# A change to a kernel

A Trainium2 kernel in raw Bass. Each change is traced through the code before it is run; then its result is given, and at the end why.

## The inputs

The reference program's inputs, by name, type and shape:

~~~text
x: float32 [2, 512, 128]
ctx_1024: float32 [2, 154, 128]
mask_BxSxS2_bk0: bool [2, 512, 154]
L0_xattn_Wq: float32 [128, 128]
L0_xattn_bq: float32 [128]
L0_xattn_Wk: float32 [128, 128]
L0_xattn_bk: float32 [128]
L0_xattn_Wv: float32 [128, 128]
L0_xattn_bv: float32 [128]
L0_xattn_Wo: float32 [128, 128]
L0_xattn_bo: float32 [128]
L0_ffn_gate_w: float32 [8, 128]
L0_ffn_ln_w: float32 [128]
L0_ffn_ln_b: float32 [128]
L0_ffn_fc1s: float32 [8, 512, 128]
L0_ffn_b1s: float32 [8, 512]
L0_ffn_fc2s: float32 [8, 128, 512]
L0_ffn_b2s: float32 [8, 128]
L1_xattn_W_attn: float32 [128, 256]
L1_ffn_Wr: float32 [128, 32]
L1_ffn_br: float32 [32]
L1_ffn_Wg_s: float32 [128, 64]
L1_ffn_bg_s: float32 [64]
L1_ffn_Wu_s: float32 [128, 64]
L1_ffn_bu_s: float32 [64]
L1_ffn_Wd_s: float32 [64, 128]
L1_ffn_bd_s: float32 [128]
L1_ffn_Wg: float32 [32, 128, 64]
L1_ffn_bg: float32 [32, 64]
L1_ffn_Wu: float32 [32, 128, 64]
L1_ffn_bu: float32 [32, 64]
L1_ffn_Wd: float32 [32, 64, 128]
L1_ffn_bd: float32 [32, 128]
~~~

## The kernel

This version passes the check below. Parts that the changes do not touch are left out, as marked.

~~~python
from contextlib import ExitStack
import numpy as np
import concourse.bass as bass
from concourse import mybir
P = 128
D = 128
B, S = 2, 512
T = B * S // P
TB = T // B
SK = 154
SH = SK // 2
HEADS, DH = 16, 8
# ... lines 13 to 18 left out
COMBOS = 2 * B
# ... lines 20 to 22 left out
QUADS = 2 * COMBOS
# ... lines 24 to 51 left out
VGROUPS = ((0, 4), (4, HBLK))
# ... lines 53 to 65 left out
def maxes(cc, part):
    return part + 1 if cc == 0 else 2 + PARTS * (cc - 1) + part + 1
# ... lines 68 to 76 left out
def build(nc, x_d, ctx2_d, mask_d, watt_d, pack_d, rows_d, gate_d, fc1_d, fc2_d, wout_d, wr_d, rec_d,
          bd_d, out_d):
    with ExitStack() as ctx:
# ... lines 80 to 96 left out
        bank = ctx.enter_context(nc.psum_tensor("bank", [P, 8, 512], F32))
# ... lines 98 to 159 left out
        osb = sb("osb", [P, S])
# ... lines 161 to 188 left out
        esel = osb[:, :].bitcast(BF16)
# ... lines 190 to 202 left out
        mT_psum mT_ready score_psum exp_done pv_done osb_ready aq_psum att_ready at_psum attT_ready proj_psum xbo_ready
        pad_zero ones_ready sm_filled x1_ready x1T_psum x1T_ready logit_psum lgsub_ready lgexp_ready sc_ready screp_ready srep_psum srep_ready
# ... lines 205 to 213 left out
        Z = {n: sem(n) for n in names}
# ... lines 215 to 257 left out
        def _(pool):
# ... lines 259 to 314 left out
            pool.wait_ge(Z["pv_done"], len(ROUNDS) * COMBOS)
# ... lines 316 to 343 left out
            for _ in ("x2", "x3"):
                rsqrt(shifts=True)
                rsqrt()
            for n in range(SPLITS, PAIRS):
                split(n)
        @block.vector
        def _(dve):
            chain = [0]
            def link(ins):
                chain[0] += 1
                ins.then_inc(Z["dve_chain"], 1)
                dve.wait_ge(Z["dve_chain"], chain[0])
            norms = [0]
            def measure(src, t0, twice=False):
                h = norms[0] % 2
                norms[0] += 1
                for i in range(TB):
                    ins = dve.bn_stats(stats[:, h, i, :], src[:, t0 + i, :])
                link(ins)
                return aggregate(norms[0], twice)
            def aggregate(n, twice=False):
                h = (n - 1) % 2
                for i in range(TB):
                    ins = dve.bn_aggr(mv[:, h, i, :], stats[:, h, i, :])
                link(ins)
                dve.tensor_scalar(negmean[:, h], mv[:, h, :, 0], -1.0, None, ALU.mult)
                dve.tensor_scalar_add(vareps[:, h], mv[:, h, :, 1], EPS).then_inc(Z["var_ready"], 1)
                if twice:
                    dve.tensor_scalar(vtwice[:, h], mv[:, h, :, 1], 1.0 + EPS, EPS * EPS, ALU.mult, ALU.add)\
                        .then_inc(Z["twice_var"], 1)
                return n
            def center(n, src, dst, t0, done):
                h = (n - 1) % 2
                dve.wait_ge(Z["rstd_ready"], n)
                for i in range(TB):
                    dve.tensor_scalar(dst[:, t0 + i, :], src[:, t0 + i, :], mv[:, h, i, 0:1], rstd[:, h, i:i + 1],
                                      ALU.subtract, ALU.mult).then_inc(Z[done], 1)
            def norm(src, dst, t0, done):
                center(measure(src, t0), src, dst, t0, done)
            dve.wait_ge(L["x0"], 16)
            norm(x, xn, 0, "xn_ready")
            dve.wait_ge(L["pack"], 16)
            def k_lo(g):
                dve.wait_ge(Z["khi_ready"], g + 1)
                low = kh[2 * QW:3 * QW, g, :, :].rearrange("p b k -> p (b k)")
                dve.scalar_tensor_tensor(low, keys_bank(g)[2 * QW:3 * QW, :], const("bk")[2 * QW:3 * QW, g:g + 1], f32(low),
                                         ALU.add, ALU.subtract).then_inc(Z["klo_ready"], 1)
            def q_lo(cc):
                dve.wait_ge(Z["qhi_ready"], cc + 1)
                low = qs[QW:2 * QW, cc % QSLOTS, :]
                dve.scalar_tensor_tensor(low, bank[QW:2 * QW, 6, :], const("bq")[QW:2 * QW, cc % 4:cc % 4 + 1], f32(low),
                                         ALU.add, ALU.subtract).then_inc(Z["qlo_ready"], 1)
            def maxima(cc, part):
                at = cc // 2 % 2 * TB
                dve.wait_ge(Z["rough_done"], maxes(cc, part))
                if cc == 0:
                    dst = smax[:, 2 * part:2 * part + 2, 0:HQ]
                    src = flat[:, 3 * 512 * part:3 * 512 * part + 2 * HALF].rearrange("p (t h k) -> p t h k", t=2, h=HQ)
                else:
                    pair, kind = divmod(part, 3)
                    at, h0 = at + 2 * pair, cc % 2 * QW
                    if kind < 2:
                        dst = smax[:, at + kind, h0:h0 + 3]
                        src = bank[:, kind, 0:3 * SK].rearrange("p (h k) -> p h k", h=3)
                    else:
                        dst = smax[:, at:at + 2, h0 + 3]
                        src = bank[:, 2, 0:2 * SK].rearrange("p (t k) -> p t k", t=2)
                dve.tensor_reduce(dst, src, AX.X, ALU.max).then_inc(Z["max_done"], 1)
            def normalise(c, part=None):
                g = c % 2
                dve.wait_ge(Z["aq_psum"], c + 1 + (part or 0))
# ... lines 415 to 421 stand in the diff
                dve.tensor_tensor(to, turned_[:, :, 0:2 * DH].rearrange("p n (h d) -> p n h d", h=2),
                                  rden[:, 4 * i0:4 * i1, :, None].broadcast_to([P, n, 2, DH]), ALU.mult)\
                    .then_inc(Z["att_ready"], 1)
            def residual(b, c0=0, c1=S):
                dve.wait_ge(Z["proj_psum"], b + 1 + (c0 > 0))
                dve.wait_ge(Z["xbo_ready"], 1)
                v = x1[:, b * TB:(b + 1) * TB, :].rearrange("p t d -> p (t d)")[:, c0:c1]
                dve.tensor_tensor(v, bank[:, 4 if c0 else 6 + b, c0:c1], v, ALU.add).then_inc(Z["x1_ready"], 1)
            k_lo(0)
            dve.wait_ge(Z["klo_ready"], 1)
            dve.wait_ge(Z["pad_zero"], 3)
            dve.tensor_tensor(*expansion(0)).then_inc(Z["k_first"], 1)
            k_lo(1)
            def logit_bank(b):
                return bank[:, (2, 6)[b], 0:TB * E0].rearrange("p (t e) -> p t e", t=TB)
            def gate_shift(b, n):
                ts, h = slice(b * TB, (b + 1) * TB), (n - 1) % 2
                link(dve.tensor_tensor(lg[:, ts], mv[:, h, :, 0, None].broadcast_to([P, TB, E0]),
                                       gsum[:, None, :].broadcast_to([P, TB, E0]), ALU.mult))
                dve.wait_ge(Z["logit_psum"], b + 1)
                link(dve.tensor_tensor(lg[:, ts], logit_bank(b), lg[:, ts], ALU.add))
                dve.wait_ge(Z["rstd_ready"], n)
                link(dve.tensor_tensor(lg[:, ts], lg[:, ts], rstd[:, h, :, None].broadcast_to([P, TB, E0]), ALU.mult))
                link(dve.tensor_reduce(small[:, 0, ts], lg[:, ts], AX.X, ALU.max))
                dve.tensor_tensor(lg[:, ts], lg[:, ts], small[:, 0, ts, None].broadcast_to([P, TB, E0]), ALU.subtract)\
                    .then_inc(Z["lgsub_ready"], 1)
            def gate_scores(b):
                ts = slice(b * TB, (b + 1) * TB)
                dve.wait_ge(Z["lgexp_ready"], b + 1)
                link(dve.tensor_reduce(small[:, 1, ts], lg[:, ts], AX.X, ALU.add))
                link(dve.reciprocal(small[:, 2, ts], small[:, 1, ts]))
                dve.tensor_tensor(sc[:, ts], lg[:, ts], small[:, 2, ts, None].broadcast_to([P, TB, E0]), ALU.mult)\
                    .then_inc(Z["sc_ready"], 1)
                dve.wait_ge(Z["sc_ready"], b + 1)
                dve.tensor_copy(screp[:, ts], sc[:, ts, :, None].broadcast_to([P, TB, E0, P // E0]))\
                    .then_inc(Z["screp_ready"], 1)
            q_lo(0)
            k_lo(2)
            maxima(0, 0)
            maxima(0, 1)
            k_lo(3)
            q_lo(1)
            dve.wait_ge(L["x1"], 16)
            second = measure(x, TB)
            maxima(1, 0)
            q_lo(2)
            maxima(1, 1)
            maxima(1, 2)
            maxima(1, 3)
            center(second, x, xn, TB, "xn_ready")
            maxima(1, 4)
            maxima(1, 5)
            maxima(2, 0)
            maxima(2, 1)
            maxima(2, 2)
            q_lo(3)
            maxima(2, 3)
            maxima(2, 4)
            maxima(2, 5)
            maxima(3, 0)
            maxima(3, 1)
            maxima(3, 2)
            q_lo(4)
            maxima(3, 3)
            maxima(3, 4)
            maxima(3, 5)
            maxima(4, 0)
            maxima(4, 1)
            q_lo(5)
            maxima(4, 2)
            maxima(4, 3)
            maxima(4, 4)
            maxima(4, 5)
            maxima(5, 0)
            maxima(5, 1)
            maxima(5, 2)
            maxima(5, 3)
            q_lo(6)
            maxima(5, 4)
            maxima(5, 5)
            maxima(6, 0)
            q_lo(7)
            maxima(6, 1)
            maxima(6, 2)
            normalise(0)
            maxima(6, 3)
            maxima(6, 4)
            maxima(6, 5)
            maxima(7, 0)
            maxima(7, 1)
            maxima(7, 2)
            maxima(7, 3)
            maxima(7, 4)
            normalise(1)
            maxima(7, 5)
            dve.wait_ge(L["mask"], 16)
            dve.tensor_scalar(keep[:, :, :], mask[:, :, :], 0.0, None, ALU.is_equal).then_inc(Z["keep_ready"], 1)
            dve.wait_ge(L["late"], 48)
            dve.tensor_copy(trib[:, :], const("tri")).then_inc(Z["consts_ready"], 1)
            dve.tensor_copy(groupb[:, :], const("group")).then_inc(Z["consts_ready"], 1)
            residual(0)
# ... lines 523 to 533 stand in the diff
                residual(1, a * S // 2, (a + 1) * S // 2)
                dve.wait_ge(Z["x1_ready"], 2 + a)
                for i in (2 * a, 2 * a + 1):
# ... lines 537 to 542 stand in the diff
            for k, shift in enumerate(SHIFTS):
                dve.tensor_scalar(junk[:, :], srep[:, :], const("cand0") if k == 0 else cand[:, :].bitcast(F32),
                                  0.0, ALU.is_ge, ALU.add, accum_out=count[:, :]).then_inc(Z["count_ready"], 1)
                dve.wait_ge(Z["count_ready"], k + 1)
                dve.tensor_scalar(okb[:, :], count[:, :], CAP - 0.5, None, ALU.is_ge).then_inc(Z["ok_ready"], 1)
                jg = const("jg")[:, k:k + 1] if k <= EXACT else None
                if 1 <= k < EXACT:
                    link(dve.tensor_scalar(base[:, :], cand[:, :], jg, None, ALU.add))
                elif k == EXACT:
                    dve.tensor_scalar(prefix[:, :], cand[:, :], jg, None, ALU.add).then_inc(Z["prefix_ready"], 1)
                dve.wait_ge(Z["nok_psum"], k + 1)
                nok = bank[:, 7, 0:1]
                if k < EXACT:
                    dve.tensor_scalar(cand[:, :], nok, float(1 << shift), base[:, :] if k else const("jf")[:, 0:1],
                                      ALU.mult, ALU.add).then_inc(Z["cand_ready"], 1)
                    dve.wait_ge(Z["cand_ready"], k + 1)
                    continue
                last = k + 1 == len(SHIFTS)
                if not last:
                    dve.tensor_scalar(delta[:, 0:1], nok, float(1 << shift), const("jf")[:, k:k + 1], ALU.mult, ALU.add)\
                        .then_inc(Z["delta_ready"], 1)
                dve.tensor_scalar(delta[:, 1:2], nok, -1.0, float(1 << shift), ALU.add, ALU.mult)\
                    .then_inc(Z["delta_ready"], 1)
                dve.wait_ge(Z["delta_ready"], 2 * (k - EXACT) + (1 if last else 2))
                dve.wait_ge(Z["prefix_ready"], k - EXACT + 1)
                if not last:
                    dve.tensor_tensor(cand[:, :], prefix[:, :], delta[:, 0:1], ALU.bitwise_or)\
                        .then_inc(Z["cand_ready"], 1)
                dve.tensor_tensor(prefix[:, :], prefix[:, :], delta[:, 1:2], ALU.bitwise_or)\
                    .then_inc(Z["prefix_ready"], 1)
                if not last:
                    dve.wait_ge(Z["cand_ready"], k + 1)
            dve.wait_ge(Z["thr_psum"], 1)
            link(dve.tensor_copy(thr[:, :], bank[:, 6, 0:P].rearrange("p (e j) -> p e j", e=E0)[:, :, 0]))
            tb = thr[:, None, :].broadcast_to([P, T, E0])
            dve.tensor_tensor(gteq[:, 0], sc[:, :, :], tb, ALU.is_gt).then_inc(Z["gteq_ready"], 1)
            dve.tensor_tensor(gteq[:, 1], sc[:, :, :], tb, ALU.is_equal).then_inc(Z["gteq_ready"], 1)
            dve.wait_ge(Z["pre_psum"], 2)
            upto = bank[:, 6, 0:T * E0].rearrange("p (t e) -> p t e", t=T)
            link(dve.scalar_tensor_tensor(work[:, 0], upto, float(CAP), gteq[:, 1], ALU.is_lt, ALU.mult))
            link(dve.tensor_tensor(work[:, 1], work[:, 0], gteq[:, 0], ALU.add))
            dve.wait_ge(Z["pre_ready"], 1)
            link(dve.scalar_tensor_tensor(work[:, 2], upto, float(CAP), pre[:, :, :], ALU.min, ALU.add))
            dve.scalar_tensor_tensor(slot[:, :, :], work[:, 2], -NOSLOT, work[:, 1], ALU.add, ALU.mult)\
                .then_inc(Z["slot_ready"], 1)
            dve.wait_ge(Z["slot_ready"], 1)
            def picks(g, t):
                n = E0 // 2
                dve.tensor_tensor(pick[:, t, g * n:(g + 1) * n, :], const("iota")[:, None, :].broadcast_to([P, n, P]),
                                  slot[:, t, g * n:(g + 1) * n, None].broadcast_to([P, n, P]), ALU.is_equal)\
                    .then_inc(Z["pick_ready"], 1)
            def picks_turned(e):
                for b in range(B):
                    if b and e >= 2:
                        low_out(e - 2)
                    dve.wait_ge(Z["slotb_psum"], 2 * e + b + 1)
                    dve.tensor_scalar(pickT[:, e, b * S:(b + 1) * S], bank[:, 5, :], const("row"), None, ALU.is_equal)\
                        .then_inc(Z["pickT_ready"], 1)
            def slot_scores(g):
                dve.wait_ge(Z["w_psum"], g + 1)
                n = E0 // 2
                dve.tensor_copy(wslot[:, g * n:(g + 1) * n], bank[:, 1, 0:n]).then_inc(Z["w_ready"], 1)
            def low_out(e):
                dve.wait_ge(Z["ohi_ready"], e + 1)
                dve.scalar_tensor_tensor(olo[:, e, :], bank[:, 4, 0:D], wslot[:, e:e + 1], f32(ohi[:, e, :]),
                                         ALU.mult, ALU.subtract).then_inc(Z["olo_ready"], 1)
            for t in range(T):
                picks(0, t)
            for e in range(E0):
                picks_turned(e)
                if e in (1, E0 // 2):
                    slot_scores(2 * e // E0)
# ... lines 615 to 726 left out
        def _(act):
# ... lines 728 to 746 left out
            def values(b, r):
                if b and r == 0:
                    act.wait_ge(Z["vaug_ready"], 4 * b)
                i0, i1 = VGROUPS[r]
                act.wait_ge(Z["v_psum"], 2 * b + r + 1)
                act.copy(vraw[:, i0:i1, :].rearrange("p i d -> p (i d)"), bank[:, 6, 0:(i1 - i0) * P])\
# ... lines 753 to 761 left out
            def outputs(c, c0=0, c1=S):
# ... lines 763 to 765 left out
                act.copy(osb[:, c0:c1], bank[:, 5, c0:c1]).then_inc(Z["osb_ready"], 1)
# ... lines 767 to 770 left out
            def gate_input(b):
                act.wait_ge(Z["x1T_psum"], b + 1)
                act.copy(xnT[:, b * S:(b + 1) * S], bank[:, b, :]).then_inc(Z["x1T_ready"], 1)
            def gate_exp(b):
                act.wait_ge(Z["lgsub_ready"], b + 1)
                v = lg[:, b * TB:(b + 1) * TB, :]
                act.activation(v, v, ACT.Exp).then_inc(Z["lgexp_ready"], 1)
# ... lines 778 to 789 left out
                act.wait_ge(Z["score_psum"], n + 1)
                if n >= RING:
                    cm, im = divmod(n - RING, NBLK)
                    act.wait_ge(Z["pv_done"], len(ROUNDS) * cm + ROUND_OF[ORDER[cm][im]] + 1)
                act.activation(pT[:, n % RING, :], bank[:, 3 + n % 2, :], ACT.Exp, scale=float(DH) ** -0.5)\
                    .then_inc(Z["exp_done"], 1)
            keys(3)
            queries(1)
            act.wait_ge(L["late"], 48)
            indicators(act.copy, 0)
            minus_max(0)
            queries(2)
            exponents(0, 0)
            exponents(0, 1)
            values(0, 0)
            exponents(0, 2)
            values(0, 1)
            exponents(0, 3)
            turned(1)
            exponents(0, 4)
            minus_max(1)
            queries(3)
            exponents(0, 5)
            exponents(0, 6)
            exponents(0, 7)
            queries(4)
            exponents(0, 8)
            queries(5)
            exponents(0, 9)
            minus_max(2)
            minus_max(3)
            exponents(1, 0)
            exponents(1, 1)
            exponents(1, 2)
            exponents(1, 3)
            exponents(1, 4)
            outputs(0)
            queries(6)
            exponents(1, 5)
            exponents(1, 6)
            exponents(1, 7)
            exponents(1, 8)
            minus_max(4)
            minus_max(5)
            queries(7)
            exponents(1, 9)
            exponents(2, 0)
            exponents(2, 1)
            exponents(2, 2)
            values(1, 0)
            outputs(1)
            exponents(2, 3)
            exponents(2, 4)
            values(1, 1)
            exponents(2, 5)
            exponents(2, 6)
            exponents(2, 7)
            exponents(2, 8)
            minus_max(6)
            minus_max(7)
            exponents(2, 9)
            exponents(3, 0)
            with_bias(0)
            exponents(3, 1)
            exponents(3, 2)
            exponents(3, 3)
            outputs(2)
            exponents(3, 4)
            exponents(3, 5)
            exponents(3, 6)
            exponents(3, 7)
# ... lines 861 to 873 stand in the diff
                act.wait_ge(Z["twice_ready"], 2 * b + 2)
                act.wait_ge(Z["x1_ready"], 1 + 2 * b)
                center(x1, xn, b * TB, b, "yh_ready", rtwice, shtwice)
            act.wait_ge(Z["cw_psum"], 1)
            act.copy(cwa[:, :, :].rearrange("p b d -> p (b d)"), bank[0:SH, 0, 0:B * D])
            act.copy(cwb[:, :, :].rearrange("p b d -> p (b d)"), bank[0:SH, 0, B * D:2 * B * D])\
                .then_inc(Z["cw_ready"], 1)
            act.wait_ge(Z["yh_ready"], T)
            act.copy(yhi[:, :, :], xn[:, :, :]).then_inc(Z["yhi_ready"], 1)
            act.wait_ge(Z["sc_ready"], 2)
            act.copy(schl[:, :, 0:E0], sc[:, :, :]).then_inc(Z["schi_ready"], 1)
            act.copy(esel[:, :].rearrange("p (e j) -> p e j", e=E0), ident[:, 0:E0, None].broadcast_to([P, E0, P]))\
                .then_inc(Z["esel_ready"], 1)
            for b in range(B):
                act.wait_ge(Z["shift_ready"], 2 * b + 2)
                center(x1, res, b * TB, b, "res_ready", rplus, shift)
            act.wait_ge(Z["warm_done"], 1)
            act.activation(warm[:, :], neghalf[:, 0:1], ACT.Gelu_apprx_tanh).then_inc(Z["warm_done"], 1)
            act.wait_ge(Z["pre_psum"], 1)
            act.copy(pre[:, :, :].rearrange("p t e -> p (t e)"), bank[:, 7, 0:T * E0]).then_inc(Z["pre_ready"], 1)
            for b in range(B):
                act.wait_ge(Z["slotT_psum"], b + 1)
                if b == 0:
                    act.wait_ge(Z["cleared"], 2)
                act.copy(slotT[0:E0, b * S:(b + 1) * S], bank[0:E0, 6 + b, :]).then_inc(Z["slotT_ready"], 1)
            def gathered(g):
                act.wait_ge(Z["gath_psum"], g + 1)
                for c0, c1 in ((0, P), (P, S)):
                    act.activation(ygT[:, g * S + c0:g * S + c1], bank[:, 0, c0:c1], ACT.Identity, bias=const("ln_b"),
                                   scale=const("ln_w")).then_inc(Z["ygT_ready"], 1)
            def gathered_scores(g):
                cs = slice(g * S, (g + 1) * S)
                act.wait_ge(Z["wrow_psum"], g + 1)
                act.copy(wrow[:, cs], bank[0:2 * E0, 1, :]).then_inc(Z["wrow_ready"], 1)
            def high_out(e):
                act.wait_ge(Z["fc2_psum"], e + 1)
                act.wait_ge(Z["w_ready"], 1 + 2 * e // E0)
                act.activation(ohi[:, e, :], bank[:, 4, 0:D], ACT.Copy, scale=wslot[:, e:e + 1])\
                    .then_inc(Z["ohi_ready"], 1)
            gathered(0)
            for e in range(E0):
                if e >= 2:
                    high_out(e - 2)
                act.wait_ge(Z["fc1_psum"], e + 1)
                for f in range(FT):
                    act.activation(hid[:, e % 2, f, :], bank[:, 2 + e % 2, f * P:(f + 1) * P], ACT.Gelu_apprx_tanh,
                                   bias=b1[:, e, f:f + 1]).then_inc(Z["hid_ready"], 1)
                if e == 0:
                    gathered_scores(0)
                if e == 3:
                    gathered(1)
                    gathered_scores(1)
            high_out(E0 - 2)
            high_out(E0 - 1)
            for b in range(B):
                act.wait_ge(Z["scat_psum"], b + 1)
                act.copy(xnT[:, b * S:(b + 1) * S], bank[:, 6 + b, :]).then_inc(Z["scT_ready"], 1)
            act.wait_ge(Z["shift_ready"], 5)
            center(x2, xn, 0, 0, "y2a_ready")
            for b in range(B):
                act.wait_ge(Z["y2T_psum"], b + 1)
                act.copy(xnT[:, b * S:(b + 1) * S], bank[:, 6 + b, :]).then_inc(Z["y2T_ready"], 1)
            def exponents(b, i0, i1):
                act.wait_ge(Z["negmax_ready"], b + 1)
                for t in range(b * TB + i0, b * TB + i1):
                    act.activation(sm[:, t, :], sm[:, t, :], ACT.Exp, bias=negmax[:, t:t + 1],
                                   accum_out=ssum[:, t:t + 1]).then_inc(Z["p1_ready"], 1)
            def turned_exponents(b):
                act.wait_ge(Z["p1T_psum"], b + 1)
                act.copy(pTa[:, b, :], bank[0:SH, b, :]).then_inc(Z["p1T_ready"], 1)
                act.copy(pTb[:, b, :], bank[0:SH, 3 + 2 * b, :]).then_inc(Z["p1T_ready"], 1)
# ... lines 945 to 999 left out
        def _(pe):
            def turn(dst, src, n=P):
                return pe.transpose(dst, src, ident[0:n, 0:n])
            def idle_work(n, to):
                moving = pack[:, PACK["tri"][0]:PACK["group"][1]].bitcast(BF16)
                for _ in range(n):
                    pe.matmul(bank[:, to, :], onesb[:, :], moving, start=True, stop=True)
# ... lines 1007 to 1015 left out
            def early_work(n, to):
                for _ in range(n):
                    pe.matmul(bank[:, to, :], onesb[:, :], onesb[:, None, :].broadcast_to([P, 4, P]), start=True, stop=True)
            pe.wait_ge(Z["consts_ready"], 3)
            early_work(14, 7)
# ... lines 1021 to 1030 left out
            def turned(b):
                take6(Z["xnT_ready"], b + 1)
                pe.wait_ge(Z["xn_ready"], TB * (b + 1))
                for i in range(TB):
                    ins = turn(bank[:, 6, i * P:(i + 1) * P], xn[:, b * TB + i, :])
# ... lines 1036 to 1044 left out
            def values(b, r):
# ... lines 1046 to 1048 left out
                i0, i1 = VGROUPS[r]
                for i in range(i0, i1):
                    o = (P * i) % SK
                    ins = pe.matmul(bank[:, 6, (i - i0) * D:(i - i0 + 1) * D], ctx2[:, b, o:o + P], wv,
                                    start=True, stop=True)
                ins.then_inc(Z["v_psum"], 1)
            def rough(cc, part):
                def one(to, t, k0, k1):
                    return pe.matmul(to, qs[0:3 * QW, cc % QSLOTS, t * P:(t + 1) * P], ks[0:3 * QW, cc, k0:k1],
                                     start=True, stop=True)
                if part == 0:
                    pe.wait_ge(Z["qlo_ready"], cc + 1)
                    pe.wait_ge(*((Z["expanded"], cc) if cc else (Z["k_first"], 1)))
                if cc == 0:
                    if part:
                        pe.wait_ge(Z["klo_ready"], 2)
                        pe.wait_ge(Z["gsum_ready"], 1)
                    for t, parts in ((0, ((0, 512), (512, HALF))), (1, ((HALF, 1024), (1024, 2 * HALF)))):
                        for k0, k1 in parts:
                            ins = one(flat[:, 3 * 512 * part + k0:3 * 512 * part + k1], 2 * part + t,
                                      k0 - t * HALF, k1 - t * HALF)
                else:
                    before = maxes(cc, part - 3) if part > 2 else maxes(cc - 1, part + 3) if cc > 1 else maxes(0, 1)
                    pe.wait_ge(Z["max_done"], before)
                    pair, kind = divmod(part, 3)
                    if kind < 2:
                        ins = one(bank[:, kind, 0:3 * SK], 2 * pair + kind, 0, 3 * SK)
                    else:
                        for t in range(2):
                            ins = one(bank[:, 2, t * SK:(t + 1) * SK], 2 * pair + t, 3 * SK, HALF)
                ins.then_inc(Z["rough_done"], 1)
            def maxima(cc, both=False):
                take7(Z["mT_ready"], cc + 1 + both)
                pe.wait_ge(Z["max_done"], maxes(cc + both, PARTS - 1 if cc else 1))
                q0, q1 = (0, QW + HQ) if both else (cc % 2 * QW, cc % 2 * QW + HQ)
                for i in range(TB):
                    ins = turn(bank[0:q1 - q0, 7, i * P:(i + 1) * P], smax[:, cc // 2 % 2 * TB + i, q0:q1])
                ins.then_inc(Z["mT_psum"], 1)
            def scores(c, i):
                n = c * NBLK + i
                q, j = divmod(ORDER[c][i], HBLK)
                cc = 2 * c + q
                if n >= 2:
                    pe.wait_ge(Z["exp_done"], n - 1)
                if all(blk // HBLK != q for blk in ORDER[c][:i]):
                    pe.wait_ge(Z["mT_ready"], cc + 1)
                    pe.wait_ge(Z["qlo_ready"], cc + 1)
                    pe.wait_ge(*((Z["expanded"], cc) if cc else (Z["k_first"], 1)))
                pe.matmul(bank[:, 3 + n % 2, :], ks[0:KQ, cc, j * P:(j + 1) * P], qs[0:KQ, cc % QSLOTS, :],
                          start=True, stop=True).then_inc(Z["score_psum"], 1)
            def attend(c, r):
                b, g = c // 2, c % 2
                if r == 0:
                    pe.wait_ge(Z["vaug_ready"], 4 * (b + 1))
                    pe.wait_ge(Z["ones_ready"], b + 1)
                    if c:
                        pe.wait_ge(Z["osb_ready"], c)
                pe.wait_ge(Z["exp_done"], c * NBLK + max(ORDER[c].index(blk) for _, _, blk in ROUNDS[r]) + 1)
                for j, s, blk in ROUNDS[r]:
                    at = ORDER[c].index(blk)
                    ins = pe.matmul(bank[32 * j:32 * j + 32, 5, :], vaug[:, b, g, 3 * j + s, :],
                                    pT[:, (c * NBLK + at) % RING, :], start=(r == 0), stop=(r == len(ROUNDS) - 1))
                ins.then_inc(Z["pv_done"], 1)
            def out_turned(c):
                take7(Z["att_ready"], c + 1)
                pe.wait_ge(Z["osb_ready"], c + 1)
                for i in range(TB):
                    ins = turn(bank[:, 7, i * P:(i + 1) * P], osb[:, i * P:(i + 1) * P])
                ins.then_inc(Z["aq_psum"], 1)
            def back_turned(b):
                take6(Z["attT_ready"], b + 1)
                pe.wait_ge(Z["att_ready"], 2 * (b + 1))
                for i in range(TB):
                    ins = turn(bank[:, 6, i * P:(i + 1) * P], att[:, i * P:(i + 1) * P])
                ins.then_inc(Z["at_psum"], 1)
# ... lines 1124 to 1134 stand in the diff
                for i in (2 * part, 2 * part + 1):
                    ins = turn(bank[:, part, i * P:(i + 1) * P], att[:, i * P:(i + 1) * P])
                ins.then_inc(Z["at_psum"], 1)
            def project(b):
                if b == 0:
                    take6(Z["x1_ready"], 1)
                else:
                    pe.wait_ge(Z["mT_ready"], QUADS)
                    pe.wait_ge(Z["att_ready"], COMBOS - 1)
                for i in range(TB):
                    half = b and i >= TB // 2
                    pe.wait_ge(Z["attT_ready"], b + 1 + half)
                    ins = pe.matmul(bank[:, 4 if half else 6 + b, i * P:(i + 1) * P], attT[:, i * P:(i + 1) * P],
                                    wo, start=True, stop=True)
                    if i == TB - 1 or (b and i == TB // 2 - 1):
                        ins.then_inc(Z["proj_psum"], 1)
            def gate_turn(b):
                for i in range(TB):
                    pe.wait_ge(Z["x1_ready"], 1 if b == 0 else 2 + 2 * i // TB)
                    ins = turn(bank[:, b, i * P:(i + 1) * P], x1[:, b * TB + i, :])
                ins.then_inc(Z["x1T_psum"], 1)
            def logits(b):
                pe.wait_ge(L["gate"], 16)
                pe.wait_ge(Z["x1T_ready"], b + 1)
                for i in range(TB):
                    t = b * TB + i
                    ins = pe.matmul(bank[:, (2, 6)[b], i * E0:(i + 1) * E0], xnT[:, t * P:(t + 1) * P], gate[:, :],
                                    start=True, stop=True)
                ins.then_inc(Z["logit_psum"], 1)
            def score_rows(b):
                pe.wait_ge(Z["screp_ready"], b + 1)
                for i in range(TB):
                    ins = turn(bank[:, 3 + b, i * P:(i + 1) * P], screp[:, b * TB + i].rearrange("p e j -> p (e j)"))
                ins.then_inc(Z["srep_psum"], 1)
            turned(0)
            early_work(2, 7)
            queries(0)
            keys(2)
            pe.wait_ge(L["gate"], 16)
            pe.matmul(bank[:, 5, 0:E0], neghalf[:, 0:1].broadcast_to([P, P]), gate[:, :], start=True, stop=True)\
                .then_inc(Z["gsum_psum"], 1)
            early_work(4, 0)
            rough(0, 0)
            keys(3)
            rough(0, 1)
            queries(1)
            pe.wait_ge(Z["max_done"], 1)
            early_work(4, 0)
            maxima(0)
            queries(2)
            rough(1, 0)
            rough(1, 1)
            scores(0, 0)
            rough(1, 2)
            rough(1, 3)
            scores(0, 1)
            scores(0, 2)
            values(0, 0)
            rough(1, 4)
            rough(1, 5)
            scores(0, 3)
            values(0, 1)
            rough(2, 0)
            scores(0, 4)
            turned(1)
            rough(2, 1)
            maxima(1)
            queries(3)
            rough(2, 2)
            scores(0, 5)
            rough(2, 3)
# ... lines 1206 to 1227 left out
            scores(1, 0)
            scores(1, 1)
            attend(0, 2)
            scores(1, 2)
            rough(4, 5)
            scores(1, 3)
            rough(5, 0)
            rough(5, 1)
            scores(1, 4)
            queries(6)
            scores(1, 5)
            rough(5, 2)
            scores(1, 6)
            rough(5, 3)
            rough(5, 4)
            attend(1, 0)
            scores(1, 7)
            scores(1, 8)
            rough(5, 5)
            queries(7)
            maxima(4, both=True)
            attend(1, 1)
            rough(6, 0)
            rough(6, 1)
            scores(1, 9)
            rough(6, 2)
            scores(2, 0)
            out_turned(0)
            rough(6, 3)
            scores(2, 1)
            scores(2, 2)
            rough(6, 4)
            values(1, 0)
            rough(6, 5)
            attend(1, 2)
            rough(7, 0)
            scores(2, 3)
            scores(2, 4)
            rough(7, 1)
            values(1, 1)
            rough(7, 2)
            scores(2, 5)
            rough(7, 3)
            rough(7, 4)
            scores(2, 6)
            out_turned(1)
            scores(2, 7)
            rough(7, 5)
            scores(2, 8)
            attend(2, 0)
            maxima(6, both=True)
            scores(2, 9)
            attend(2, 1)
            scores(3, 0)
            back_turned(0)
            scores(3, 1)
            scores(3, 2)
            attend(2, 2)
            scores(3, 3)
            project(0)
            scores(3, 4)
            scores(3, 5)
            attend(3, 0)
            scores(3, 6)
            out_turned(2)
            scores(3, 7)
            scores(3, 8)
            gate_turn(0)
            scores(3, 9)
            attend(3, 1)
            attend(3, 2)
            logits(0)
# ... lines 1300 to 1311 stand in the diff
            pe.wait_ge(L["wout"], 16)
            for b in range(B):
                pe.matmul(bank[0:SH, 0, b * D:(b + 1) * D], ctx2[:, b, 0:SH], wout[:, 0, :], start=True, stop=True)
                ins = pe.matmul(bank[0:SH, 0, (B + b) * D:(B + b + 1) * D], ctx2[:, b, SH:SK], wout[:, 0, :],
                                start=True, stop=True)
            ins.then_inc(Z["cw_psum"], 1)
            pe.wait_ge(Z["consts_ready"], 6)
            pe.wait_ge(Z["x1_ready"], 3)
            for k in range(len(SHIFTS)):
                pe.wait_ge(Z["ok_ready"], k + 1)
                if 1 <= k <= EXACT:
                    pe.wait_ge(Z["cand_ready"], k)
                elif k:
                    pe.wait_ge(Z["delta_ready"], 2 * (k - EXACT))
                pe.matmul(bank[:, 7, 0:1], groupb[:, :], okb[:, :], start=True, stop=True).then_inc(Z["nok_psum"], 1)
                if k + 1 < len(SHIFTS):
                    idle_work(5, 5)
            pe.wait_ge(Z["prefix_ready"], len(SHIFTS) - EXACT + 1)
            turn(bank[:, 6, 0:P], prefix[:, :].bitcast(F32).broadcast_to([P, P])).then_inc(Z["thr_psum"], 1)
            pe.wait_ge(Z["gteq_ready"], 2)
            upto = bank[:, 6, 0:T * E0].rearrange("p (t e) -> p t e", t=T)
            less = bank[:, 7, 0:T * E0].rearrange("p (t e) -> p t e", t=T)
            pe.matmul(bank[:, 7, 0:T * E0], trib[:, :], gteq[:, 0].rearrange("p t e -> p (t e)"), start=True, stop=False)
            for t in range(T):
                ins = pe.matmul(less[:, 0:t + 1, :], minusb[:, :], gteq[:, 0, t, None, :].broadcast_to([P, t + 1, E0]),
                                start=False, stop=(t == T - 1))
            ins.then_inc(Z["pre_psum"], 1)
            pe.matmul(bank[:, 6, 0:T * E0], trib[:, :], gteq[:, 1].rearrange("p t e -> p (t e)"), start=True, stop=False)
            for t in range(T - 1):
                n = T - 1 - t
                pe.matmul(upto[:, t + 1:, :], onesb[:, :], gteq[:, 1, t, None, :].broadcast_to([P, n, E0]),
                          start=False, stop=False)
            for t in range(T):
                ins = pe.matmul(upto, onesb[:, :], gteq[:, 0, t, None, :].broadcast_to([P, T, E0]),
                                start=False, stop=(t == T - 1))
            ins.then_inc(Z["pre_psum"], 1)
            idle_work(6, 5)
            pe.wait_ge(L["fc1"], 16)
            pe.wait_ge(L["fc2"], 16)
            pe.wait_ge(L["rows"], 16)
            pe.wait_ge(Z["slot_ready"], 1)
            for b in range(B):
                for i in range(TB):
                    ins = turn(bank[0:E0, 6 + b, i * P:(i + 1) * P], slot[:, b * TB + i, :])
                ins.then_inc(Z["slotT_psum"], 1)
            pe.wait_ge(Z["ylo_ready"], 1)
            pe.wait_ge(Z["sclo_ready"], 1)
            def gather(g, t0, t1):
                n = E0 // 2
                if g and t0 == 0 and t1:
                    pe.wait_ge(Z["ygT_ready"], 2 * g)
                for t in range(t0, t1):
                    pe.wait_ge(Z["pick_ready"], T * g + t + 1)
                    to = pick[:, t, g * n:(g + 1) * n, :].rearrange("p e s -> p (e s)")
                    pe.matmul(bank[:, 0, :], yhi[:, t, :], to, start=(t == 0), stop=False)
                    ins = pe.matmul(bank[:, 0, :], ylo[:, t, :], to, start=False, stop=(t == T - 1))
                    if t == T - 1:
                        ins.then_inc(Z["gath_psum"], 1)
            def gather_scores(g):
                n = E0 // 2
                if g:
                    pe.wait_ge(Z["w_ready"], g)
                for t in range(T):
                    ins = pe.matmul(bank[0:2 * E0, 1, :], schl[:, t, :],
                                    pick[:, t, g * n:(g + 1) * n, :].rearrange("p e s -> p (e s)"),
                                    start=(t == 0), stop=(t == T - 1))
                ins.then_inc(Z["wrow_psum"], 1)
            def slot_scores(g):
                n = E0 // 2
                pe.wait_ge(Z["wrow_ready"], g + 1)
                for j in range(n):
# ... lines 1383 to 1436 left out
            for b in range(B):
                pe.wait_ge(Z["scT_ready"], b + 1)
                for i in range(TB):
                    ins = turn(bank[:, b, i * P:(i + 1) * P], xnT[:, (b * TB + i) * P:(b * TB + i + 1) * P])
                ins.then_inc(Z["back_psum"], 1)
            idle_work(12, 5)
            pe.wait_ge(L["wr"], 16)
            tile = lambda b, i: slice((b * TB + i) * P, (b * TB + i + 1) * P)
            def inputs_turned(b):
                for i in range(TB):
                    pe.wait_ge(Z["y2_ready" if b else "y2a_ready"], i + 1)
                    ins = turn(bank[:, 6 + b, i * P:(i + 1) * P], xn[:, b * TB + i, :])
# ... lines 1449 to 1460 left out
            def exponents_turned(b):
                for i in range(TB):
                    pe.wait_ge(Z["p1_ready"], TB * b + i + 1)
                    turn(bank[0:SH, b, i * P:(i + 1) * P], sm[:, b * TB + i, 0:SH])
                    ins = turn(bank[0:SH, 3 + 2 * b, i * P:(i + 1) * P], sm[:, b * TB + i, SH:SK])
# ... lines 1466 to 1473 left out
            def ffn_input_turned(b):
                for i in range(TB):
                    pe.wait_ge(Z["y3_ready" if b else "y3a_ready"], i + 1)
                    ins = turn(bank[:, 6 + b, i * P:(i + 1) * P], y0[:, b * TB + i, :])
# ... lines 1478 to 1487 left out
            def router_turned(b):
                pe.wait_ge(Z["wsel_ready"], b + 1)
                for i in range(TB):
                    ins = turn(bank[0:E1, (4, 7)[b], i * P:(i + 1) * P], wsel[:, b * TB + i, :])
# ... lines 1492 to 1535 left out
            def result_turned(b):
                pe.wait_ge(Z["yT_ready"], b + 1)
                for i in range(TB):
                    c = (b * TB + i) * P
                    ins = turn(bank[:, 6 + b, i * P:(i + 1) * P], yT[:, c:c + P])
# ... lines 1541 to 1552 left out
            idle_work(4, 5)
# ... lines 1554 to 1663 left out
~~~

## The check

Each version is built for the chip and then run in the instruction-level simulator with its race detector on. The run must end, and the outputs must be finite and agree with the reference within bounds. A version can fail by a data race, a semaphore race, a deadlock, NaN or inf, wrong values, a read of memory that it has not written, or a refusal by the build. The simulator fills memory that was never written with NaN and refuses most reads of bytes that still belong to an earlier tile.

## Change 1, to the kernel above

~~~diff
--- before.py
+++ after.py
@@ -415,7 +415,7 @@
                 if c == 2:
                     dve.wait_ge(Z["at_psum"], 1)
                 i0, i1 = (0, TB) if part is None else (2 * part, 2 * part + 2)
-                turned_ = bank[:, 7 if part is None else (6, 2)[part], i0 * P:i1 * P].rearrange("p (n c) -> p n c", c=32)
+                turned_ = bank[:, 7 if part is None else (6, 3)[part], i0 * P:i1 * P].rearrange("p (n c) -> p n c", c=32)
                 to = att[:, i0 * P:i1 * P].rearrange("p (n g h d) -> p n g h d", g=2, h=2, d=DH)[:, :, g]
                 n = 4 * (i1 - i0)
                 link(dve.reciprocal(rden[:, 4 * i0:4 * i1, :], turned_[:, :, 2 * DH:2 * DH + 2]))
@@ -523,11 +523,11 @@
             dve.wait_ge(Z["x1_ready"], 1)
             n = measure(x1, 0, twice=True)
             normalise(2)
+            dve.wait_ge(Z["att_ready"], COMBOS - 1)
+            for part in range(2):
+                normalise(COMBOS - 1, part)
             dve.wait_ge(Z["gsum_ready"], 1)
             gate_shift(0, n)
-            for part in range(2):
-                normalise(COMBOS - 1, part)
-            gate_scores(0)
             norms[0] += 1
             n = norms[0]
             for a in range(2):
@@ -537,6 +537,7 @@
                     ins = dve.bn_stats(stats[:, (n - 1) % 2, i, :], x1[:, TB + i, :])
             link(ins)
             aggregate(n, twice=True)
+            gate_scores(0)
             gate_shift(1, n)
             gate_scores(1)
             dve.wait_ge(Z["srep_ready"], 2)
@@ -861,13 +862,13 @@
             exponents(3, 8)
             exponents(3, 9)
             gate_input(0)
-            gate_exp(0)
             for c0, c1 in ((0, S // 2), (S // 2, S)):
                 outputs(COMBOS - 1, c0, c1)
             for c0, c1 in ((0, S // 2), (S // 2, S)):
                 with_bias(1, c0, c1)
+            gate_exp(0)
+            gate_input(1)
             gate_rows(0)
-            gate_input(1)
             gate_exp(1)
             gate_rows(1)
             for b in range(B):
@@ -1124,11 +1125,9 @@
             def last_out_turned(part):
                 if part == 0:
                     take6(Z["att_ready"], COMBOS)
-                else:
-                    pe.wait_ge(Z["lgsub_ready"], 1)
                 pe.wait_ge(Z["osb_ready"], COMBOS + part)
                 for i in (2 * part, 2 * part + 1):
-                    ins = turn(bank[:, 2 if part else 6, i * P:(i + 1) * P], osb[:, i * P:(i + 1) * P])
+                    ins = turn(bank[:, 3 if part else 6, i * P:(i + 1) * P], osb[:, i * P:(i + 1) * P])
                 ins.then_inc(Z["aq_psum"], 1)
             def last_back_turned(part):
                 pe.wait_ge(Z["att_ready"], COMBOS + part)
@@ -1300,12 +1299,14 @@
             pe.wait_ge(Z["consts_ready"], 6)
             for part in range(2):
                 last_out_turned(part)
+            early_work(2, 2)
             for part in range(2):
                 last_back_turned(part)
+            early_work(2, 2)
             project(1)
+            early_work(3, 2)
+            gate_turn(1)
             score_rows(0)
-            gate_turn(1)
-            idle_work(3, 5)
             logits(1)
             idle_work(9, 5)
             score_rows(1)
~~~

### Trace

1. The diff in order:
 - DVE `normalise`, part 1, reads bank 3 instead of 2.
 - DVE moves both `normalise(COMBOS - 1, part)` calls ahead of `gate_shift(0, n)`, behind a new wait `att_ready` ≥ 3. `gate_scores(0)` moves after `aggregate`.
 - ACT moves `gate_exp(0)` behind `outputs(3)` and `with_bias(1)`, and `gate_input(1)` ahead of `gate_rows(0)`.
 - PE `last_out_turned(1)` writes bank 3 and loses its wait `lgsub_ready` ≥ 1.
 - PE gains `early_work(2, 2)` twice and `early_work(3, 2)` once, puts `gate_turn(1)` before `score_rows(0)`, and drops `idle_work(3, 5)`.

2. Bank 3, part 1: is it free when the PE writes it? The last score there is n = 38, read by ACT in `exponents(3,8)`. `last_out_turned(1)` waits `osb_ready` ≥ 5, then 4 + 1 = 5 is confirmed by `COMBOS + part`. ACT's increments for combo 3 come from `outputs(COMBOS - 1, ...)`, issued after `exponents(3,9)`. ACT is strict FIFO, and the bank 3 read precedes the osb copy that carries the increment. The PE's own writes are in program order. The next writer of bank 3 is `score_rows(0)`. It follows `gate_turn(1)`, whose i = 2 and 3 wait `x1_ready` ≥ 3. DVE's `residual(1, ...)` provides that after waiting on `proj_psum`. The projection needs `attT_ready`, which rests on `last_back_turned(1)` waiting `att_ready` ≥ 5, and that increment follows the read of bank 3. Free at both ends.

3. New DVE wait: `att_ready` ≥ 3 is met by `normalise(0)`, `(1)`, `(2)`. The parts then wait `aq_psum` ≥ 4 and 5, matching one increment per part after three earlier ones. It orders the `rden` and `att` work behind combo 2 and cannot block.

4. Does the new order close a cycle? PE `last_out_turned` needs ACT `outputs(3)`, which no longer stands behind `gate_exp(0)`. DVE gives `att_ready` 4 and 5, then `gate_shift(0)` increments `lgsub_ready` to 1. `logit_psum` 1 was already incremented by `logits(0)`. The projection feeds `residual(1)`, `x1_ready` 2 and 3, and `gate_turn(1)`. ACT can do `gate_exp(0)`, then `gate_input(1)` on `x1T_psum` 2. `gate_scores(0)` waits `lgexp_ready` 1, then gives `screp_ready` 1 to `score_rows(0)`. `logits(1)` follows on `x1T_ready` 2. No cycle appears among the printed lines; the `gate_rows` body is left out.

5. Statistics halves: `gate_shift(0, n)` reads `mv[:, h]` and `rstd[:, h]` before the later `aggregate(n, twice=True)` on the other half, since `norms[0]` rose by one. `gate_scores(0)` touches `small` and `lg` for batch 0 only, so its move past `aggregate` overlaps nothing there.

6. Bank 2 is now targeted by `early_work(2, 2)`. Who owns it at that moment? `logit_bank(b)` is `bank[:, (2, 6)[b], 0:TB * E0]`, so batch 0's logits lie in bank 2 from column 0. The PE runs `logits(0)`, then the wait on `consts_ready`, then both `last_out_turned` parts, then `early_work(2, 2)`. That helper runs `pe.matmul(bank[:, to, :], onesb[:, :], ..., start=True, stop=True)` with 4·128 = 512 moving columns: the entire bank on all partitions is overwritten.

7. Could a wait hold the PE until DVE has read the logits? The reader is `dve.tensor_tensor(lg[:, ts], logit_bank(b), lg[:, ts], ALU.add)` in `gate_shift(0, n)`. Its completion shows in `lgsub_ready` 1. The removed branch had `pe.wait_ge(Z["lgsub_ready"], 1)`, the guard for bank 2. What remains before the first filler is `consts_ready` ≥ 6, `take6(att_ready, 4)` whose left-out body concerns what it is passed, and `osb_ready` 4 and 5. The requested `att_ready` 4 is for the bank 6 claim in a helper not printed; were it a true wait for DVE's fourth increment, it would precede the very `aq_psum` that increment needs. `osb_ready` comes from ACT before `gate_exp(0)`.

8. From the other side, DVE reaches `gate_shift(0)` only after `normalise(3, 1)`, which waits `aq_psum` ≥ 5. That increment is on the last turn immediately before `early_work(2, 2)`. The filler's completion increments nothing DVE waits on before the logit read. Thus neither write-before-read nor read-before-write is ordered; most likely the fillers land first and replace the logits. The Trainium skill's PSUM page also says TensorE writing and VectorE reading one bank × quadrant together is a collision.

9. The second `early_work(2, 2)` waits only for `att_ready` 4 and 5, both earlier than the logit read in DVE order, so it is exposed too. `early_work(3, 2)` follows `project(1)`, whose waits do not cover `lgsub_ready` in printed lines.

10. Weighing: bank 3 and the reordered waits hold. Bank 2 is unguarded on every schedule, and the detector should report it before wrong gate scores reach an output. The forecast is a data race between the PE filler and DVE's read of batch 0's logits.

Verdict before the run: it fails with a data race (chance of passing: 3 in 100).

### Result

The version failed with a data race.

~~~text
PsumBankConflict: PSUM bank conflict (core 0): DVE READ(bank) and the earlier PE WRITE(bank) both use PSUM bank 2, partitions 0-31, and nothing orders them: the earlier instruction is PE instruction #267 and engine DVE is only synchronized with PE instructions through #259.
Prior Instruction I-2202 :  PE Matmult out=[dt.float32@bank_set+1024:[[4096, 128], [1, 512]]] in=[dt.bfloat16@onesb_set:[[128, 128], [0, 4], [1, 128]], dt.bfloat16@onesb_set:[[128, 128], [1, 128]]] start_tensor_calc=True stop_tensor_calc=True tile_size=(128, 128) tile_position=(0, 0) 
Current Instruction I-491 : DVE TensorTensor wait:S[logit_psum]>=1 out=[dt.float32@lg_set:[[64, 128], [1, 32]]] in=[dt.float32@bank_set+1024:[[4096, 128], [1, 32]], dt.float32@lg_set:[[64, 128], [1, 32]]] op=AluOpType.add  update:S[dve_chain]++1
~~~

## Trying a fix

Steps 6 to 9 found this: PE #267 writes bank 2 while DVE I-491 reads `logit_bank(0)`, with DVE synchronized only through #259. All three fillers need a bank with no live data. Bank 5 serves.

~~~diff
--- before.py
+++ after.py
@@ -1300,10 +1300,10 @@
             for part in range(2):
                 last_out_turned(part)
-            early_work(2, 2)
+            early_work(2, 5)
             for part in range(2):
                 last_back_turned(part)
-            early_work(2, 2)
+            early_work(2, 5)
             project(1)
-            early_work(3, 2)
+            early_work(3, 5)
             gate_turn(1)
             score_rows(0)
~~~

Bank 2 keeps the logits until `gate_shift(0, n)` reads them. Bank 5's last printed reader before the fillers is `outputs(COMBOS - 1, ...)`; `last_out_turned(1)` waits for its second half through `osb_ready` 5, and `attend(3, 2)` precedes in queue order. No semaphore count changes. The remaining risk is a left-out reader of bank 5, or a fault in the moved gate work that this race hid; both look unlikely. Chance of passing: 90 in 100.

The patched version passed the check.

The run confirms that bank 5 is free for all three filler calls and that no second fault shows in the moved gate work; the patched version was not run on a chip. The patch cures the fault: the batch 0 logits stay untouched, and no wait is added. It gives up the change's choice of bank 2 for the fillers, and nothing else. The left-out readers of bank 5 were rightly called a remaining risk.

## Why change 1 failed

The rule that decides the case comes from the message and the Trainium skill's PSUM page: two engines' accesses to one bank × quadrant have to be ordered. Before the change no filler wrote bank 2 here, and `pe.wait_ge(Z["lgsub_ready"], 1)` kept the turn of part 1 behind the logit read. A chip could be harmed: a filler landing first replaces the logits, and overlapping in time raises `PSUM_COLLISION` (not run).

The trace in hindsight. The forecast was right, by the real cause. Steps 6 to 8 decided it, and they hold. Step 9's exposure of the second pair is borne out: the write in the message is likely its last matmul, counting two fillers, four back turns and two fillers after the turn that DVE waited for. Step 7's reading of `take6` and step 4's `gate_rows` rested on left-out lines. The bank 3 move and the new DVE order, cleared in steps 2 to 4, also stand in the patched version. Step 8's "most likely the fillers land first" was a guess about timing; the message has the PE write as the earlier one, and on a chip it was not run.

To carry over. When filler matmuls are aimed at a PSUM bank, find the bank's pending accesses by other engines and the PE wait that follows them. A wait by the other engine on earlier PE work does not hold back later PE writes.
